# Last-pair rework of the fused AdaLN, attention and FFN kernel: expert products moved to idle PSUM banks, deferred second output half, earlier router matmuls

A Trainium2 kernel in raw Bass, reviewed for correctness before it was run.

## The reference

~~~python
import numpy as np
import jax
import jax.numpy as jnp
def _softmax(x, axis=-1):
    return jax.nn.softmax(x, axis=axis)
def _gelu(x):
    return jax.nn.gelu(x, approximate=True)
def _silu(x):
    return jax.nn.silu(x)
def _sigmoid(x):
    return jax.nn.sigmoid(x)
def _layernorm(x, axis=-1, eps=1e-05):
    m = jnp.mean(x, axis=axis, keepdims=True)
    v = jnp.var(x, axis=axis, keepdims=True)
    return (x - m) / jnp.sqrt(v + eps)
def _scatter_add(tgt, idx, src, axis=0):
    return tgt.at[idx].add(src)
def _segment_sum(src, seg, n):
    return jax.ops.segment_sum(src, seg, n)
kernel_name = 'mk_adaln_attn_ffn_d1_seqx_r4_cca5c3'
def setup_inputs(seed: int=0):
    np.random.seed(seed)
    _w = jnp.asarray
    def _rec_inputs():
        import jax
        import jax.numpy as jnp
        _rk = jax.random.key(seed)
        x = -0.000125 + 0.9999 * jax.random.normal(jax.random.fold_in(_rk, 1), (32, 64, 1024), jnp.float32)
        _lenS = 64 - jax.random.randint(jax.random.fold_in(_rk, 7), (32,), 0, max(1, 64 // 4) + 1, jnp.int32)
        _lenS2 = 64 - jax.random.randint(jax.random.fold_in(_rk, 8), (32,), 0, max(1, 64 // 4) + 1, jnp.int32)
        cond_128 = 0.0061147 + 1.02565 * jax.random.normal(jax.random.fold_in(_rk, 11), (32, 128), jnp.float32)
        fside_S_0 = -0.022604 + 0.987366 * jax.random.normal(jax.random.fold_in(_rk, 12), (64,), jnp.float32)
        return (x, cond_128, fside_S_0)
    x, cond_128, fside_S_0 = _rec_inputs()
    def _L0_cond_setup():
        import jax, jax.numpy as jnp
        import numpy as np
        K = 8
        T = 1.0
        D_EMBD = 128
        IN_C = 64
        OUT_C = 64
        BS = 32
        H = 1024
        HID = 128
        key = jax.random.key(seed)
        ks = jax.random.split(key, 10)
        s = lambda fan_in: 1.0 / np.sqrt(fan_in)
        return {'x': jax.random.normal(ks[0], (BS, IN_C, H), dtype=jnp.float32), 'embedding': jax.random.normal(ks[1], (BS, D_EMBD), dtype=jnp.float32), 'W0': jax.random.normal(ks[2], (D_EMBD, HID), dtype=jnp.float32) * s(D_EMBD), 'b0': jnp.zeros((HID,), dtype=jnp.float32), 'W1': jax.random.normal(ks[3], (HID, HID), dtype=jnp.float32) * s(HID), 'b1': jnp.zeros((HID,), dtype=jnp.float32), 'W2': jax.random.normal(ks[4], (HID, K), dtype=jnp.float32) * s(HID), 'b2': jnp.zeros((K,), dtype=jnp.float32), 'weight': jax.random.normal(ks[5], (K, OUT_C, IN_C, 1), dtype=jnp.float32) * s(IN_C), 'bias_k': jax.random.normal(ks[6], (K, OUT_C), dtype=jnp.float32) * 0.1}
    _L0_cond_all = _L0_cond_setup()
    _L0_cond_in = {k: v for k, v in _L0_cond_all.items() if k in ('W0', 'b0', 'W1', 'b1', 'W2', 'b2', 'weight', 'bias_k')}
    del _L0_cond_all
    def _L0_attn_setup():
        import jax, jax.numpy as jnp
        import numpy as np
        HDC_DIM = 1024
        N_HEADS = 4
        HEAD_DIM = HDC_DIM // N_HEADS
        def _ste_sign(w):
            alpha = jnp.mean(jnp.abs(w), axis=-1, keepdims=True)
            hard = alpha * jnp.sign(w)
            hard = jnp.where(hard == 0, alpha, hard)
            return jax.lax.stop_gradient(hard - w) + w
        key = jax.random.key(seed)
        kx, kq, kk, kv = jax.random.split(key, 4)
        B, T = (4, 512)
        x = jax.random.normal(kx, (B, T, HDC_DIM), dtype=jnp.float32)
        bv_q = jax.random.normal(kq, (N_HEADS, HEAD_DIM), dtype=jnp.float32) * 0.02
        bv_k = jax.random.normal(kk, (N_HEADS, HEAD_DIM), dtype=jnp.float32) * 0.02
        bv_v = jax.random.normal(kv, (N_HEADS, HEAD_DIM), dtype=jnp.float32) * 0.02
        return {'x': x, 'bv_q': bv_q, 'bv_k': bv_k, 'bv_v': bv_v}
    _L0_attn_all = _L0_attn_setup()
    _L0_attn_in = {k: v for k, v in _L0_attn_all.items() if k in ('bv_q', 'bv_k', 'bv_v')}
    del _L0_attn_all
    def _L0_cond2_setup():
        import jax, jax.numpy as jnp
        import numpy as np
        from jax import lax
        N, C_IN, L = (32, 64, 1024)
        C_OUT, K, GROUPS = (64, 9, 4)
        C_DIM, PAD, STRIDE = (128, 4, 1)
        key = jax.random.key(seed)
        k1, k2, k3, k4, k5 = jax.random.split(key, 5)
        x = jax.random.normal(k1, (N, C_IN, L), dtype=jnp.float32)
        c = jax.random.normal(k2, (N, C_DIM), dtype=jnp.float32)
        weight = jax.random.normal(k3, (C_OUT, C_IN // GROUPS, K), dtype=jnp.float32)
        c_weight = jax.random.normal(k4, (C_OUT, C_DIM), dtype=jnp.float32)
        bias = jax.random.normal(k5, (C_OUT,), dtype=jnp.float32)
        return {'x': x, 'c': c, 'weight': weight, 'c_weight': c_weight, 'bias': bias}
    _L0_cond2_all = _L0_cond2_setup()
    _L0_cond2_in = {k: v for k, v in _L0_cond2_all.items() if k in ('weight', 'c_weight')}
    del _L0_cond2_all
    def _L0_ffn_setup():
        import jax, jax.numpy as jnp
        import numpy as np
        IN_F = 1024
        OUT_F = 1024
        RANK = 8
        NUM_EXPERTS = 64
        TOP_K = 16
        ROUTER_DIM = 16
        ALPHA = 32
        SCALING = ALPHA / TOP_K
        BOTTLENECK = NUM_EXPERTS * RANK
        key = jax.random.key(seed)
        ks = jax.random.split(key, 5)
        x = jax.random.normal(ks[0], (4, 1024, IN_F), dtype=jnp.float32)
        bound_a = float(np.sqrt(6.0 / IN_F))
        A_w = jax.random.uniform(ks[1], (BOTTLENECK, IN_F), jnp.float32, -bound_a, bound_a)
        B_w = jax.random.normal(ks[2], (OUT_F, BOTTLENECK), dtype=jnp.float32) * 0.02
        Wq_w = jax.random.normal(ks[3], (ROUTER_DIM, IN_F), dtype=jnp.float32) * 0.02
        keys = jax.random.normal(ks[4], (NUM_EXPERTS, ROUTER_DIM), dtype=jnp.float32) * 0.01
        return {'x': x, 'A_w': A_w, 'B_w': B_w, 'Wq_w': Wq_w, 'keys': keys}
    _L0_ffn_all = _L0_ffn_setup()
    _L0_ffn_in = {k: v for k, v in _L0_ffn_all.items() if k in ('A_w', 'B_w', 'Wq_w', 'keys')}
    del _L0_ffn_all
    return {'x': x, 'cond_128': cond_128, 'fside_S_0': fside_S_0, 'L0_cond_W0': _L0_cond_in['W0'], 'L0_cond_b0': _L0_cond_in['b0'], 'L0_cond_W1': _L0_cond_in['W1'], 'L0_cond_b1': _L0_cond_in['b1'], 'L0_cond_W2': _L0_cond_in['W2'], 'L0_cond_b2': _L0_cond_in['b2'], 'L0_cond_weight': _L0_cond_in['weight'], 'L0_cond_bias_k': _L0_cond_in['bias_k'], 'L0_attn_bv_q': _L0_attn_in['bv_q'], 'L0_attn_bv_k': _L0_attn_in['bv_k'], 'L0_attn_bv_v': _L0_attn_in['bv_v'], 'L0_cond2_weight': _L0_cond2_in['weight'], 'L0_cond2_c_weight': _L0_cond2_in['c_weight'], 'L0_ffn_A_w': _L0_ffn_in['A_w'], 'L0_ffn_B_w': _L0_ffn_in['B_w'], 'L0_ffn_Wq_w': _L0_ffn_in['Wq_w'], 'L0_ffn_keys': _L0_ffn_in['keys']}
def reference(x, cond_128, fside_S_0, L0_cond_W0, L0_cond_b0, L0_cond_W1, L0_cond_b1, L0_cond_W2, L0_cond_b2, L0_cond_weight, L0_cond_bias_k, L0_attn_bv_q, L0_attn_bv_k, L0_attn_bv_v, L0_cond2_weight, L0_cond2_c_weight, L0_ffn_A_w, L0_ffn_B_w, L0_ffn_Wq_w, L0_ffn_keys):
    import jax
    import jax.numpy as jnp
    def _L0_cond_ref(x, embedding, W0, b0, W1, b1, W2, b2, weight, bias_k):
        import jax, jax.numpy as jnp
        import numpy as np
        K = 8
        T = 1.0
        D_EMBD = 128
        IN_C = 64
        OUT_C = 64
        BS = 32
        H = 1024
        HID = 128
        h = jax.nn.gelu(embedding @ W0 + b0, approximate=False)
        h = jax.nn.gelu(h @ W1 + b1, approximate=False)
        att = jax.nn.softmax((h @ W2 + b2) / T, axis=-1)
        agg_w = jnp.einsum('bk,koi->boi', att, weight[..., 0])
        agg_b = att @ bias_k
        out = jnp.einsum('boi,bih->boh', agg_w, x) + agg_b[:, :, None]
        return out
    def _L0_attn_ref(x, bv_q, bv_k, bv_v):
        import jax, jax.numpy as jnp
        import numpy as np
        HDC_DIM = 1024
        N_HEADS = 4
        HEAD_DIM = HDC_DIM // N_HEADS
        def _ste_sign(w):
            alpha = jnp.mean(jnp.abs(w), axis=-1, keepdims=True)
            hard = alpha * jnp.sign(w)
            hard = jnp.where(hard == 0, alpha, hard)
            return jax.lax.stop_gradient(hard - w) + w
        B, T, D = x.shape
        H, HD = (N_HEADS, HEAD_DIM)
        scale = HD ** (-0.5)
        q_bind = _ste_sign(bv_q)
        k_bind = _ste_sign(bv_k)
        v_bind = _ste_sign(bv_v)
        xh = x.reshape(B, T, H, HD)
        Q = xh * q_bind
        K = xh * k_bind
        V = xh * v_bind
        scores = jnp.einsum('bthd,bshd->bhts', Q, K) * scale
        causal = jnp.tril(jnp.ones((T, T), dtype=bool))
        attn = jnp.where(causal, jax.nn.sigmoid(scores * 4.0), 0.0)
        out = jnp.einsum('bhts,bshd->bthd', attn, V)
        return out.reshape(B, T, D)
    def _L0_cond2_ref(x, c, weight, c_weight, bias):
        import jax, jax.numpy as jnp
        import numpy as np
        from jax import lax
        N, C_IN, L = (32, 64, 1024)
        C_OUT, K, GROUPS = (64, 9, 4)
        C_DIM, PAD, STRIDE = (128, 4, 1)
        out = lax.conv_general_dilated(x, weight, window_strides=(STRIDE,), padding=[(PAD, PAD)], dimension_numbers=('NCH', 'OIH', 'NCH'), feature_group_count=GROUPS)
        ctx = jnp.einsum('nd,od->no', c, c_weight)
        out = out + ctx[:, :, None] + bias[None, :, None]
        return out
    def _L0_ffn_ref(x, A_w, B_w, Wq_w, keys):
        import jax, jax.numpy as jnp
        import numpy as np
        IN_F = 1024
        OUT_F = 1024
        RANK = 8
        NUM_EXPERTS = 64
        TOP_K = 16
        ROUTER_DIM = 16
        ALPHA = 32
        SCALING = ALPHA / TOP_K
        BOTTLENECK = NUM_EXPERTS * RANK
        q = jnp.einsum('bsd,rd->bsr', x, Wq_w)
        scores = jnp.einsum('bsr,er->bse', q, keys)
        top_vals, top_idx = jax.lax.top_k(scores, TOP_K)
        top_w = jax.nn.softmax(top_vals, axis=-1)
        gate = jnp.sum(jax.nn.one_hot(top_idx, NUM_EXPERTS, dtype=top_w.dtype) * top_w[..., None], axis=-2)
        z = jnp.einsum('bsd,nd->bsn', x, A_w)
        z = z.reshape(*z.shape[:-1], NUM_EXPERTS, RANK)
        z_gated = (z * gate[..., None]).reshape(*z.shape[:-2], BOTTLENECK)
        out = jnp.einsum('bsn,on->bso', z_gated, B_w) * SCALING
        return out
    x = x + _L0_attn_ref(_L0_cond_ref(x, cond_128, L0_cond_W0, L0_cond_b0, L0_cond_W1, L0_cond_b1, L0_cond_W2, L0_cond_b2, L0_cond_weight, L0_cond_bias_k), L0_attn_bv_q, L0_attn_bv_k, L0_attn_bv_v)
    x = x + _L0_ffn_ref(_L0_cond2_ref(x, cond_128, L0_cond2_weight, L0_cond2_c_weight, fside_S_0), L0_ffn_A_w, L0_ffn_B_w, L0_ffn_Wq_w, L0_ffn_keys)
    return x
_drawn_inputs = setup_inputs
def setup_inputs(seed=0):
    import zlib
    import numpy as np
    out = dict(_drawn_inputs(seed))
    spreads = {'L0_cond_b0': (0.0, 1.752), 'L0_cond_b1': (0.0, 0.61), 'L0_cond_b2': (0.0, 0.554)}
    factors = {'L0_attn_bv_q': 64.0, 'L0_attn_bv_k': 64.0}
    for name, (base, spread) in spreads.items():
        noise = np.random.default_rng([zlib.crc32(name.encode()), seed]).standard_normal(out[name].shape)
        drawn = base * np.exp(spread * noise) if base else spread * noise
        out[name] = jnp.asarray(drawn.astype(out[name].dtype))
    for name, factor in factors.items():
        out[name] = (out[name] * factor).astype(out[name].dtype)
    return out
~~~

## The kernel before

This version passed the check below.

Parts that the change does not touch are left out, as marked.

~~~python
from contextlib import ExitStack
import concourse.bass as bass
from concourse import mybir
F32 = mybir.dt.float32
F32R = mybir.dt.float32r
ALU = mybir.AluOpType
ACT = mybir.ActivationFunctionType
AX = mybir.AxisListType
B, S, D = 32, 64, 1024
P = 128
PAIRS = B // 2
H, HD = 4, 256
Q = 8
M = D // Q
HM = HD // Q
NK = 8
G, GC = 4, 16
TAPS, PAD = 9, 4
E, RANK, TOPK = 64, 8, 16
NB = E * RANK
RD = 16
NT = NB // P
ZW = (NB + RD) // 2
XW = 132
SCALING = 2.0
LOWEST = -3.0e38
ROUTER_AT = (2, 5)
CH = 4
CW = S * S // CH
PACK_P = {"emb_t": B, "w0": P, "w1": P, "w2": NK, "b0": 1, "b1": 1, "bq": 2 * H, "bk": 2 * H, "cw_t": S}
PACK_M = {"wk_t": CW, "wk_n": CW, "b2": NK, "fside": S, "bias_k": S, "keys_t": E}
def columns(pack):
    at, found = 0, {}
    for name, n in pack.items():
        found[name] = slice(at, at + n)
        at += n
    return found
def adaln_attn_ffn_kernel(nc, x, pack_p, pack_m, bv, toep, a_t, b_t, out):
    ctx = ExitStack()
    with ctx:
        def sb(name, shape, dt=F32):
            return ctx.enter_context(nc.sbuf_tensor(name, shape, dt))
        def ps(name, shape):
            return ctx.enter_context(nc.psum_tensor(name, shape, F32))
        def sem(name):
            return ctx.enter_context(nc.semaphore(name))
        agg_n = nc.dram_tensor("agg_n", (B, S * S), F32, kind="Internal").ap()
        agg_t = nc.dram_tensor("agg_t", (B, S * S), F32, kind="Internal").ap()
        bias_d = nc.dram_tensor("bias_d", (B, 2 * S), F32, kind="Internal").ap()
        ident = sb("ident", [P, P])
        ones = sb("ones", [P, P])
        chunk_mask = sb("chunk_mask", [CH * NK, CH])
        mask_st = sb("mask_st", [P, S])
        mask_ts = sb("mask_ts", [P, S])
        a_raw = sb("a_raw", [P, Q, NB + RD])
        b_raw = sb("b_raw", [P, NT, D])
        a_hi = sb("a_hi", [P, Q, NB + RD], F32R)
        a_lo = sb("a_lo", [P, Q, NB + RD], F32R)
        b_hi = sb("b_hi", [P, NT, D], F32R)
        b_lo = sb("b_lo", [P, NT, D], F32R)
        toep_sb = sb("toep_sb", [P, G, 2, P])
        vb = sb("vb", [P, H, HD])
        qk = sb("qk", [P, 2 * H])
# ... lines 64 to 99 left out
        rs = sb("rs", [P, 6, E])
        q_sb = sb("q_sb", [P, RD])
        qT_sb = sb("qT_sb", [RD, P])
        gate = sb("gate", [P, 2, E])
        top8 = sb("top8", [P, 2, 8])
# ... lines 105 to 109 left out
        agg_sb = [c_sb[:].rearrange("p q m -> p (q m)"), o_sb[:].rearrange("p j c -> p (j c)")]
        ps_y = [ps(f"ps_y{i}", [P, 512]) for i in range(2)]
        ps_c = [ps(f"ps_c{i}", [P, 512]) for i in range(2)]
        ps_z = [ps(f"ps_z{i}", [P, 512]) for i in range(2)]
        ps_s = ps("ps_s", [P, 512])
        ps_t = ps("ps_t", [P, 512])
# ... lines 116 to 148 left out
        m_rdy = sem("m_rdy")
        mlo_rdy = sem("mlo_rdy")
        xhi_rdy = sem("xhi_rdy")
        xlo_rdy = sem("xlo_rdy")
        ax_mm = sem("ax_mm")
        r_rdy = sem("r_rdy")
        x1_rdy = sem("x1_rdy")
        xg_in = [sem(f"xg_in{j}") for j in range(2)]
        c_mm = sem("c_mm")
        c_rdy = sem("c_rdy")
        chi_rdy = sem("chi_rdy")
        clo_rdy = sem("clo_rdy")
        z_mm = sem("z_mm")
        q_rdy = sem("q_rdy")
        q_mm = sem("q_mm")
        qT_rdy = sem("qT_rdy")
        rs_mm = sem("rs_mm")
        route = sem("route")
        bm_rdy = sem("bm_rdy")
        exp_rdy = sem("exp_rdy")
        gate_rdy = sem("gate_rdy")
        zg_rdy = sem("zg_rdy")
        t_mm = sem("t_mm")
        zhi_rdy = sem("zhi_rdy")
        zlo_rdy = sem("zlo_rdy")
        o_mm = sem("o_mm")
        o_rdy = sem("o_rdy")
        o_out = [sem(f"o_out{i}") for i in range(2)]
        ROUTE = 9
        def wait(eng, s, value):
            if not (isinstance(value, int) and value <= 0):
                eng.wait_ge(s, value)
        def number(pair):
            return pair[0] * 2 + pair[1]
        def is_first(pair):
            return pair is not None and isinstance(pair[0], int) and number(pair) == 0
        def run(eng, step):
            step((0, 0), None, None)
            step((0, 1), (0, 0), None)
            step((1, 0), (0, 1), (0, 0))
            step((1, 1), (1, 0), (0, 1))
            with eng.Fori(1, PAIRS // 2 - 1) as i:
                step((i + 1, 0), (i, 1), (i, 0))
                step((i + 1, 1), (i + 1, 0), (i, 1))
            last = PAIRS // 2 - 1
            step(None, (last, 1), (last, 0))
            step(None, None, (last, 1))
        block = ctx.enter_context(nc.Block())
        @block.sync
        def _(sp):
            def load_pair(pair):
                n, par = number(pair), pair[1]
                wait(sp, x1_rdy, n * 2 - 2)
                sp.dma_start(x_sb[par][:].rearrange("p h d -> p (h d)"),
                             x[bass.ds(n * P, P), :]).then_inc(x_in[par], 16)
            def load_weights(pair):
                n, par = number(pair), pair[1]
                wait(sp, m_mm, n - 1)
                for dst, src, done in ((wt_sb, agg_t, wt_in), (wn_sb, agg_n, wn_in)):
                    for j in range(2):
                        lo, hi = j * S, (j + 1) * S
                        sp.dma_start(dst[par][lo:hi, lo:hi],
                                     src[bass.ds(n * 2 + j, 1), :].rearrange("a (r c) -> (a r) c", c=S)
                                     ).then_inc(done[par], 16)
            def load_bias(pair):
                n, par = number(pair), pair[1]
                wait(sp, c_rdy, n * 2 - 2)
                sp.dma_start(bias_bc[par][:].rearrange("p b k s -> p (b k s)"),
                             bias_d[bass.ds(n * 2, 2), :].rearrange("(a b) s -> a (b s)", a=1)
                             .to_broadcast([P, 4 * S])).then_inc(bias_in[par], 16)
            def regroup(pair):
                n, par = number(pair), pair[1]
                wait(sp, x1_rdy, n * 2 + 2)
                wait(sp, c_mm, n * 2)
                for j in range(2):
                    for g in range(G):
                        lo = j * S + g * GC
                        sp.dma_start(xg[:, j, g, 0:M + 1],
                                     x1_sb[par][lo:lo + GC, :, 0:M + 1]).then_inc(xg_in[j], 16)
            def store(pair, j):
                n = number(pair)
                wait(sp, o_rdy, n * 2 + 1 + j)
                sp.dma_start(out[bass.ds(n * P, P), j * 512:(j + 1) * 512],
                             o_sb[:, j, :]).then_inc(o_out[j], 16)
# ... lines 233 to 240 left out
            for form, dst, done, acts, steps in ((0, wt_sb, wt_in, 4, 9), (1, wn_sb, wn_in, 5, 10)):
                sp.wait_ge(cond_act, acts)
                sp.wait_ge(cond_dve, steps)
                for b in range(4):
                    par, lo = b // 2, (b % 2) * S
                    sp.dma_start(dst[par][lo:lo + S, lo:lo + S],
                                 agg_sb[form][b:P:B, :]).then_inc(done[par], 16)
                if form == 0:
# ... lines 249 to 260 left out
            def step(a, c, f):
                if f is not None and not is_first(f):
                    store((f[0], 0) if f[1] else (f[0] - 1, 1), 1)
                if c is not None:
                    regroup(c)
                nxt = after(a)
                if nxt is not None and not (isinstance(nxt[0], int) and number(nxt) < 2):
                    load_pair(nxt)
                    load_weights(nxt)
# ... lines 270 to 272 left out
            def after(a):
                if a is None:
                    return None
                return (a[0], 1) if a[1] == 0 else (a[0] + 1, 0)
            step((0, 0), None, None)
            step((0, 1), (0, 0), None)
            step((1, 0), (0, 1), (0, 0))
            step((1, 1), (1, 0), (0, 1))
            with sp.Fori(1, PAIRS // 2 - 2) as i:
                step((i + 1, 0), (i, 1), (i, 0))
                step((i + 1, 1), (i + 1, 0), (i, 1))
            last = PAIRS // 2 - 1
            step((last, 0), (last - 1, 1), (last - 1, 0))
            step(None, (last, 0), (last - 1, 1))
            step(None, (last, 1), (last, 0))
            step(None, None, (last, 1))
            store((last, 1), 1)
            sp.wait_ge(o_out[0], PAIRS * 16)
            sp.wait_ge(o_out[1], PAIRS * 16)
        @block.gpsimd
        def _(pool):
# ... lines 294 to 304 left out
            nc.gpsimd.affine_select(out=chunk_mask[:], in_=chunk_mask[:], compare_op=ALU.is_ge, fill=0.0,
                                    base=NK - 1, pattern=[[NK, CH]], channel_multiplier=-1
                                    ).then_inc(const_step, 1)
            for j, lo in enumerate((0, S)):
                rows = slice(lo, lo + S)
                pool.wait_ge(const_step, 6 + 2 * j)
                nc.gpsimd.affine_select(out=mask_st[rows], in_=mask_st[rows], compare_op=ALU.is_ge, fill=0.0,
# ... lines 312 to 363 left out
                    conv_low(c)
            run(pool, step)
        @block.scalar
        def _(act):
            act.dma_start(pm[:], pack_m).then_inc(pm_in, 16)
            act.wait_ge(const_step, 5)
            nc.scalar.activation(th[:, 0, 0:1], ones[:, 0:1], ACT.Gelu)
            act.wait_ge(pp_in, 16)
            act.wait_ge(cond_mm, 1)
            nc.scalar.activation(h0[:], ps_y[0][:, 0:B], ACT.Gelu, bias=pp[:, cp["b0"]]).then_inc(cond_act, 1)
            nc.scalar.activation(bqk_t[:, 0], bqk, ACT.Abs).then_inc(qk_abs, 1)
            act.wait_ge(cond_mm, 2)
            nc.scalar.activation(h1[:], ps_y[1][:, 0:B], ACT.Gelu, bias=pp[:, cp["b1"]]).then_inc(cond_act, 1)
            act.wait_ge(cond_dve, 3)
            nc.scalar.activation(lg[:, 2, :], lg[:, 1, :], ACT.Exp, accum_out=lgs[:, 1:2]).then_inc(cond_act, 1)
            act.wait_ge(bv_in, 16)
            nc.scalar.activation(kT[:].rearrange("p q m -> p (q m)"), vraw[:].rearrange("p h d -> p (h d)"),
                                 ACT.Abs).then_inc(v_abs, 1)
            for form, bank in ((0, ps_z), (1, ps_c)):
                act.wait_ge(cond_mm, 7 + 2 * form)
                nc.scalar.activation(agg_sb[form][:, 0:512], bank[0][:], ACT.Copy).then_inc(cond_act, 1)
            def split_weights():
                act.wait_ge(a_in, 16)
                nc.scalar.activation(a_hi[:], a_raw[:], ACT.Copy).then_inc(split_hi, 1)
                act.wait_ge(b_in, 16)
                nc.scalar.activation(b_hi[:], b_raw[:], ACT.Copy).then_inc(split_hi, 1)
            def x_high(pair):
                n, par = number(pair), pair[1]
                wait(act, x_in[par], pair[0] * 16 + 16)
                wait(act, ax_mm, n * 2)
                wait(act, xlo_rdy, n)
                nc.scalar.activation(x_hi[:], x_sb[par][:], ACT.Copy).then_inc(xhi_rdy, 1)
            def query_out(pair):
                n = number(pair)
                wait(act, z_mm, n * 2 + 1)
                wait(act, q_mm, n)
                nc.scalar.activation(q_sb[:], ps_z[0][:, ZW - RD:ZW], ACT.Copy).then_inc(q_rdy, 1)
                wait(act, q_mm, n + 1)
                wait(act, rs_mm, n)
                nc.scalar.activation(qT_sb[:], ps_t[0:RD, 0:P], ACT.Copy).then_inc(qT_rdy, 1)
            def router_exp(pair):
                n = number(pair)
                wait(act, route, n * ROUTE + 2)
                nc.scalar.activation(rs[:, 4, :], rs[:, 3, :], ACT.Exp).then_inc(exp_rdy, 1)
            def scores_tanh(pair):
                n = number(pair)
                wait(act, s_mm, n + 1)
                wait(act, c_step, n * 2)
                for j in range(2):
                    rows = slice(j * S, (j + 1) * S)
                    nc.scalar.activation(th[rows], ps_s[rows].rearrange("p (h t) -> p h t", h=H)[:, :, rows],
                                         ACT.Tanh, scale=2.0 * HD ** -0.5).then_inc(th_rdy, 1)
            def m_out(pair):
                n = number(pair)
                wait(act, m_mm, n + 1)
                wait(act, ax_mm, n * 2)
                for j in range(2):
                    rows = slice(j * S, (j + 1) * S)
                    nc.scalar.activation(m_hi[rows, :, rows], ps_s[rows, 0:H * S]
                                         .rearrange("p (h t) -> p h t", h=H), ACT.Copy).then_inc(m_rdy, 1)
            def zt_high(pair):
                n = number(pair)
                wait(act, t_mm, n + 1)
                wait(act, o_mm, n * 2)
                nc.scalar.activation(zt_hi[:].rearrange("p a b -> p (a b)"), ps_t[:],
                                     ACT.Copy).then_inc(zhi_rdy, 1)
            def conv_high(pair):
                n = number(pair)
                wait(act, c_rdy, n * 2 + 2)
                wait(act, z_mm, n * 2)
                nc.scalar.activation(c_hi[:], c_sb[:], ACT.Copy).then_inc(chi_rdy, 1)
            def step(a, c, f):
                if a is not None:
# ... lines 437 to 440 left out
                if a is not None:
                    scores_tanh(a)
                    m_out(a)
                if is_first(a):
                    split_weights()
                if f is not None:
# ... lines 447 to 451 left out
        def _(dve):
# ... lines 453 to 483 left out
            dve.wait_ge(cond_mm, 8)
            nc.vector.tensor_copy(agg_sb[0][:, 512:CW], ps_z[1][:]).then_inc(cond_dve, 1)
            nc.vector.reduce_sum(bqk_a[:], ps_s[:, 2 * S:2 * S + 4 * H].rearrange("p (a h j) -> p a h j", a=2, j=2),
                                 AX.X).then_inc(bind_dve, 1)
# ... lines 488 to 508 left out
            def y_out(pair):
# ... lines 510 to 513 left out
                for j in range(2):
                    wait(dve, y_mm, n * 2 + 1 + j)
                    nc.vector.tensor_tensor(yT[:, 4 * j:4 * j + 4].rearrange("p a (b t) -> p a b t", b=2),
                                            ps_y[j][:].rearrange("p (a b t) -> p a b t", a=4, b=2),
                                            bias, ALU.add).then_inc(y_rdy, 1)
            def bias_mask(pair, j):
# ... lines 520 to 523 left out
            def router(a, f):
                n = number(f)
                at = lambda k: n * ROUTE + k
                scores = ps_t[:, P:P + E]
                wait(dve, rs_mm, n + 1)
                nc.vector.tensor_copy(rs[:, 0, :], scores)
                nc.vector.max(top8[:, 0, :], scores).then_inc(route, 1)
                wait(dve, route, at(1))
                nc.vector.tensor_scalar(rs[:, 3, :], scores, top8[:, 0, 0:1], None,
                                        ALU.subtract).then_inc(route, 1)
                nc.vector.match_replace(rs[:, 1, :], top8[:, 0, :], scores, LOWEST).then_inc(route, 1)
                wait(dve, route, at(3))
                if a is not None:
                    bias_mask(a, 0)
                else:
                    nc.vector.tensor_copy(gate[:, 0, 0:1], top8[:, 0, 0:1])
                nc.vector.max(top8[:, 1, :], rs[:, 1, :]).then_inc(route, 1)
                wait(dve, route, at(4))
                if a is not None:
                    bias_mask(a, 1)
                else:
                    nc.vector.tensor_copy(gate[:, 0, 0:1], top8[:, 0, 0:1])
                nc.vector.match_replace(rs[:, 2, :], top8[:, 1, :], rs[:, 1, :], LOWEST).then_inc(route, 1)
                wait(dve, route, at(5))
                nc.vector.tensor_tensor(rs[:, 5, :], rs[:, 2, :], rs[:, 0, :], ALU.not_equal).then_inc(route, 1)
                wait(dve, exp_rdy, n + 1)
                wait(dve, route, at(6))
                nc.vector.tensor_tensor(gate[:, 0, :], rs[:, 4, :], rs[:, 5, :], ALU.mult).then_inc(route, 1)
                wait(dve, route, at(7))
                nc.vector.reduce_sum(gsum[:, 0:1], gate[:, 0, :], AX.X).then_inc(route, 1)
                wait(dve, route, at(8))
                nc.vector.reciprocal(gsum[:, 1:2], gsum[:, 0:1]).then_inc(route, 1)
                wait(dve, route, at(9))
                nc.vector.tensor_scalar(gate[:, 1, :], gate[:, 0, :], gsum[:, 1:2], SCALING,
                                        ALU.mult, ALU.mult).then_inc(gate_rdy, 1)
                wait(dve, gate_rdy, n + 1)
                wait(dve, t_mm, n)
                e0 = ZW // RANK
                for lo, hi, bank in ((e0, E, 0), (0, e0, 1)):
                    if bank == 1:
                        wait(dve, z_mm, n * 2 + 2)
                    nc.vector.tensor_tensor(
                        zg[:, lo * RANK:hi * RANK].rearrange("p (e r) -> p e r", r=RANK),
                        ps_z[bank][:, 0:(hi - lo) * RANK].rearrange("p (e r) -> p e r", r=RANK),
                        gate[:, 1, lo:hi].unsqueeze(2).to_broadcast([P, hi - lo, RANK]),
                        ALU.mult).then_inc(zg_rdy, 1)
            def masked(pair):
                n = number(pair)
                wait(dve, th_rdy, n * 2 + 2)
                wait(dve, m_mm, n)
                nc.vector.scalar_tensor_tensor(out=attnT[:], in0=th[:], scalar=1.0,
                                               in1=mask_st[:].unsqueeze(1).to_broadcast([P, H, S]),
                                               op0=ALU.add, op1=ALU.mult).then_inc(attn_rdy, 1)
                wait(dve, bm_rdy, n * 2 + 2)
                nc.vector.scalar_tensor_tensor(out=cprod[:], in0=th[:], scalar=1.0,
                                               in1=bm[:].unsqueeze(1).to_broadcast([P, H, S]),
                                               op0=ALU.add, op1=ALU.mult).then_inc(c_step, 1)
                wait(dve, c_step, n * 2 + 1)
                nc.vector.reduce_sum(cvec[:], cprod[:], AX.X).then_inc(c_step, 1)
            def conv_out(pair, j):
                n, par = number(pair), pair[1]
                wait(dve, chi_rdy, n)
                wait(dve, clo_rdy, n)
                wait(dve, c_mm, n * 2 + 1 + j)
                bias = bias_bc[par][:, j, 1, :].rearrange("p (g o) -> p g o", g=G)
                nc.vector.tensor_tensor(
                    c_sb[:, :, j * S:(j + 1) * S].rearrange("p r (g o) -> p r g o", g=G),
                    ps_c[j][:].rearrange("p (g r o) -> p r g o", g=G, r=Q),
                    bias.unsqueeze(1).to_broadcast([P, Q, G, GC]), ALU.add).then_inc(c_rdy, 1)
            def m_low(pair):
                n = number(pair)
                wait(dve, m_rdy, n * 2 + 2)
                wait(dve, ax_mm, n * 2)
                for j in range(2):
                    rows = slice(j * S, (j + 1) * S)
                    nc.vector.tensor_tensor(m_lo[rows, :, rows], ps_s[rows, 0:H * S]
                                            .rearrange("p (h t) -> p h t", h=H),
                                            m_hi[rows, :, rows].bitcast(F32), ALU.subtract).then_inc(mlo_rdy, 1)
            def zt_low(pair):
                n = number(pair)
                wait(dve, zhi_rdy, n + 1)
                wait(dve, o_mm, n * 2)
                nc.vector.tensor_tensor(zt_lo[:].rearrange("p a b -> p (a b)"), ps_t[:],
                                        zt_hi[:].bitcast(F32).rearrange("p a b -> p (a b)"),
                                        ALU.subtract).then_inc(zlo_rdy, 1)
            def attn_out(pair):
                n = number(pair)
                wait(dve, c_step, n * 2 + 2)
                for h in range(H):
                    if h % 2 == 0:
                        wait(dve, ax_mm, n * 2 + 1 + h // 2)
                    nc.vector.scalar_tensor_tensor(
                        out=r_sb[:, h, :], in0=ps_y[h // 2][:, (h % 2) * HD:(h % 2 + 1) * HD],
                        scalar=cvec[:, h:h + 1], in1=vb[:, h, :], op0=ALU.add, op1=ALU.mult).then_inc(r_rdy, 1)
            def residual(pair):
                n, par = number(pair), pair[1]
                wait(dve, r_rdy, n * 4 + 4)
                for j in range(2):
                    wait(dve, o_rdy, n * 2 - 3 + j)
                    ph = slice(4 * j, 4 * j + 4)
                    by_phase = lambda t: t[:].rearrange("p h (q m) -> p q h m", q=Q)[:, ph]
                    nc.vector.tensor_tensor(
                        x1_sb[par][:, ph, j:j + M].rearrange("p q (h m) -> p q h m", h=H),
                        by_phase(r_sb), by_phase(x_sb[par]), ALU.add).then_inc(x1_rdy, 1)
            def final(pair, j):
                n, par = number(pair), pair[1]
                wait(dve, o_mm, n * 2 + 1 + j)
                wait(dve, o_out[j], n * 16)
                nc.vector.tensor_tensor(o_sb[:, j, :].rearrange("p (q m) -> p q m", q=4),
                                        ps_z[j][:].rearrange("p (q m) -> p q m", q=4),
                                        x1_sb[par][:, 4 * j:4 * j + 4, j:j + M], ALU.add).then_inc(o_rdy, 1)
            def step(a, c, f):
                if f is not None and not is_first(f):
                    final((f[0], 0) if f[1] else (f[0] - 1, 1), 1)
                if is_first(c):
                    dve.wait_ge(consts, 2)
                if c is not None:
                    residual(c)
                if a is not None:
                    y_out(a)
                if is_first(f):
                    dve.wait_ge(split_hi, 2)
                    nc.vector.tensor_tensor(b_lo[:], b_raw[:], b_hi[:].bitcast(F32),
                                            ALU.subtract).then_inc(split_lo, 1)
                if f is not None:
                    router(a, f)
                elif a is not None:
                    bias_mask(a, 0)
                    bias_mask(a, 1)
                if is_first(c):
                    split_a(0)
                if a is not None:
                    masked(a)
                if is_first(c):
                    split_a(1)
                if is_first(c):
                    dve.wait_ge(scratch_out, 2 * CH * 16)
                    dve.wait_ge(wt_in[1], 32)
                    dve.wait_ge(wn_in[1], 32)
                if c is not None:
                    conv_out(c, 0)
                if is_first(a):
                    dve.wait_ge(consts, 2)
                if a is not None:
                    m_low(a)
                if f is not None:
                    zt_low(f)
                if c is not None:
                    conv_out(c, 1)
                if a is not None:
                    if is_first(a):
                        dve.wait_ge(v_step, 5)
                    attn_out(a)
                if f is not None:
                    final(f, 0)
            run(dve, step)
            final((PAIRS // 2 - 1, 1), 1)
        @block.tensor
        def _(pe):
            emb = pp[:, cp["emb_t"]]
            pe.wait_ge(pp_in, 16)
            nc.tensor.matmul(ps_y[0][:, 0:B], pp[:, cp["w0"]], emb, start=True, stop=True).then_inc(cond_mm, 1)
            pe.wait_ge(cond_act, 1)
            nc.tensor.matmul(ps_y[1][:, 0:B], pp[:, cp["w1"]], h0[:], start=True, stop=True).then_inc(cond_mm, 1)
            pe.wait_ge(cond_act, 2)
            nc.tensor.matmul(ps_c[0][0:B, 0:NK], h1[:], pp[:, cp["w2"]], start=True, stop=True).then_inc(cond_mm, 1)
# ... lines 690 to 701 left out
            nc.tensor.matmul(ps_s[0:B, S:2 * S], emb, pp[:, cp["cw_t"]], start=True, stop=True).then_inc(cond_mm, 1)
            for form, bank in (("wk_t", ps_z), ("wk_n", ps_c)):
                for j in range(2):
                    at = cm[form].start + j * 512
                    nc.tensor.matmul(bank[j][:], att4[:].rearrange("r c b -> r (c b)"),
                                     pm[:, at:at + 512], start=True, stop=True).then_inc(cond_mm, 1)
            def y_product(pair):
# ... lines 709 to 711 left out
                for j in range(2):
                    wait(pe, r_rdy, n * 4 - 2 + 2 * j)
                    for k in range(4):
                        h, half = 2 * j + k // 2, k % 2
                        last = nc.tensor.matmul(ps_y[j][:, k * P:(k + 1) * P],
                                                x_sb[par][:, h, half * P:(half + 1) * P],
                                                wt_sb[par][:], start=True, stop=True)
# ... lines 719 to 727 left out
                                                yT[:, 2 * h + k, :], start=(k == 0), stop=(k == 1))
                last.then_inc(s_mm, 1)
            def m_product(pair):
                n, par = number(pair), pair[1]
                wait(pe, wn_in[par], pair[0] * 32 + 32)
                wait(pe, attn_rdy, n + 1)
                nc.tensor.matmul(ps_s[:, 0:H * S], wn_sb[par][:], attnT[:].rearrange("p h t -> p (h t)"),
                                 start=True, stop=True).then_inc(m_mm, 1)
            def attn_x(pair):
                n = number(pair)
                wait(pe, xlo_rdy, n + 1)
                wait(pe, m_rdy, n * 2 + 2)
                for h in range(H):
                    for i, (w, m) in enumerate(((m_hi, x_hi), (m_hi, x_lo), (m_lo, x_hi))):
                        if h == 0 and i == 2:
                            wait(pe, mlo_rdy, n * 2 + 2)
                        last = nc.tensor.matmul(ps_y[h // 2][:, (h % 2) * HD:(h % 2 + 1) * HD], w[:, h, :],
                                                m[:, h, :], start=(i == 0), stop=(i == 2))
                    if h % 2:
                        last.then_inc(ax_mm, 1)
            def conv(pair, first, end):
                n = number(pair)
                for jg in range(first, end):
                    j, g = jg // G, jg % G
                    if g == 0:
                        wait(pe, xg_in[j], (n + 1) * G * 16)
                        wait(pe, c_rdy, n * 2 - 1 + j)
                    for k in range(2):
                        last = nc.tensor.matmul(ps_c[j][:, g * P:(g + 1) * P], xg[:, j, g, k:k + M],
                                                toep_sb[:, g, k, :], start=(k == 0), stop=(k == 1))
                    if g == G - 1:
                        last.then_inc(c_mm, 1)
            def z_product(pair):
                n = number(pair)
                wait(pe, chi_rdy, n + 1)
                for part in (1, 0):
                    wait(pe, o_rdy, n * 2 - part)
                    cols = slice(part * ZW, (part + 1) * ZW)
                    bank = ps_z[1 - part][:, 0:ZW]
                    for q in range(Q):
                        nc.tensor.matmul(bank, c_hi[:, q, :], a_hi[:, q, cols], start=(q == 0), stop=False)
                        nc.tensor.matmul(bank, c_hi[:, q, :], a_lo[:, q, cols], start=False, stop=False)
                        if part == 0 and q == ROUTER_AT[0]:
                            wait(pe, q_rdy, n + 1)
                            wait(pe, zlo_rdy, n)
                            nc.tensor.transpose(ps_t[0:RD, 0:P], q_sb[:], ident[:]).then_inc(q_mm, 1)
                        if part == 0 and q == ROUTER_AT[1]:
                            wait(pe, qT_rdy, n + 1)
                            nc.tensor.matmul(ps_t[:, P:P + E], qT_sb[:], pm[0:RD, cm["keys_t"]],
                                             start=True, stop=True).then_inc(rs_mm, 1)
                    if part == 1:
                        wait(pe, clo_rdy, n + 1)
                    for q in range(Q):
                        last = nc.tensor.matmul(bank, c_lo[:, q, :], a_hi[:, q, cols],
                                                start=False, stop=(q == Q - 1))
                    last.then_inc(z_mm, 1)
            def turn(pair):
                n = number(pair)
                wait(pe, zg_rdy, n * 2 + 2)
                for k in range(NT):
                    last = nc.tensor.transpose(ps_t[:, k * P:(k + 1) * P], zg[:, k * P:(k + 1) * P], ident[:])
                last.then_inc(t_mm, 1)
            def out_product(pair, j):
                n = number(pair)
                cols = slice(j * 512, (j + 1) * 512)
                if j == 0:
                    wait(pe, zhi_rdy, n + 1)
                for k in range(NT):
                    nc.tensor.matmul(ps_z[j][:], zt_hi[:, k, :], b_hi[:, k, cols], start=(k == 0), stop=False)
                    nc.tensor.matmul(ps_z[j][:], zt_hi[:, k, :], b_lo[:, k, cols], start=False, stop=False)
                if j == 0:
                    wait(pe, zlo_rdy, n + 1)
                for k in range(NT):
                    last = nc.tensor.matmul(ps_z[j][:], zt_lo[:, k, :], b_hi[:, k, cols],
                                            start=False, stop=(k == NT - 1))
                last.then_inc(o_mm, 1)
            def step(a, c, f):
                if a is not None:
                    y_product(a)
                if is_first(f):
                    pe.wait_ge(split_lo, 2)
                if f is not None:
                    z_product(f)
                if a is not None:
                    scores(a)
                if is_first(c):
                    pe.wait_ge(toep_in, 16)
                if c is not None:
                    conv(c, 0, G)
                if a is not None:
                    m_product(a)
                if f is not None:
                    turn(f)
                if c is not None:
                    conv(c, G, 2 * G)
                if a is not None:
                    if is_first(a):
                        pe.wait_ge(consts, 2)
                    attn_x(a)
                if is_first(f):
                    pe.wait_ge(split_lo, 3)
                if f is not None:
                    out_product(f, 0)
                    out_product(f, 1)
            run(pe, step)
def kernel(**inputs):
    import numpy as np
    import concourse.bacc as bacc
    from concourse.bass_utils import run_bass_kernel_spmd
    inp = {k: np.asarray(v) for k, v in inputs.items()}
    x = inp["x"].reshape(B * S, H, HM, Q).transpose(0, 1, 3, 2).reshape(B * S, D)
    wk = inp["L0_cond_weight"][..., 0]
    def chunks(w):
        return w.reshape(NK, CH, CW).transpose(1, 0, 2).reshape(CH * NK, CW)
    def tile_columns(w):
        return w.reshape(H, HM, 2, 4).transpose(3, 1, 0, 2).reshape(P, 2 * H)
    w = inp["L0_cond2_weight"].reshape(G, GC, GC, TAPS)
    toep = np.zeros((GC, Q, G, 2, Q, GC), w.dtype)
    for q in range(Q):
        p = q + PAD if q < PAD else q - PAD
        for k in range(2):
            for r in range(Q):
                tap = p + Q * k - r
                if 0 <= tap < TAPS:
                    toep[:, q, :, k, r, :] = w[:, :, :, tap].transpose(2, 0, 1)
    small = {
        "emb_t": inp["cond_128"].T,
        "w0": inp["L0_cond_W0"], "b0": inp["L0_cond_b0"].reshape(P, 1),
        "w1": inp["L0_cond_W1"], "b1": inp["L0_cond_b1"].reshape(P, 1),
        "w2": inp["L0_cond_W2"], "b2": np.broadcast_to(inp["L0_cond_b2"], (B, NK)),
        "wk_n": chunks(wk.reshape(NK, S * S)),
        "wk_t": chunks(wk.transpose(0, 2, 1).reshape(NK, S * S)),
        "bias_k": inp["L0_cond_bias_k"],
        "bq": tile_columns(inp["L0_attn_bv_q"]),
        "bk": tile_columns(inp["L0_attn_bv_k"]),
        "cw_t": inp["L0_cond2_c_weight"].T,
        "fside": np.broadcast_to(inp["fside_S_0"], (B, S)),
        "keys_t": inp["L0_ffn_keys"].T,
    }
    def pack(names, rows):
        packed = np.zeros((rows, sum(names.values())), np.float32)
        for name, cols in columns(names).items():
            packed[:small[name].shape[0], cols] = small[name]
        return packed
    arrays = {
        "x": x,
# ... lines 874 to 876 left out
        "toep": toep.reshape(P, G, 2, P),
        "a_t": np.concatenate([inp["L0_ffn_A_w"].T, inp["L0_ffn_Wq_w"].T], 1).reshape(M, Q, NB + RD),
        "b_t": inp["L0_ffn_B_w"].T.reshape(NT, P, M, Q).transpose(1, 0, 3, 2).reshape(P, NT, D),
    }
    arrays = {f"in_{k}": np.ascontiguousarray(v) for k, v in arrays.items()}
    nc = bacc.Bacc("TRN2", target_bir_lowering=False, num_devices=1)
    args = [nc.dram_tensor(k, v.shape, F32, kind="ExternalInput").ap() for k, v in arrays.items()]
    out = nc.dram_tensor("out", (B * S, D), F32, kind="ExternalOutput").ap()
    adaln_attn_ffn_kernel(nc, *args, out)
    r = run_bass_kernel_spmd(nc, [arrays], core_ids=[0])
    got = r.results[0]["out"]
    return got.reshape(B, S, Q, M).transpose(0, 1, 3, 2).reshape(B, S, D)
~~~

## The change

The pipeline's tail is serial: the last pair's expert product must wait until the previous pair's output halves have left `ps_z`. For the last pair the change puts the expert product into `ps_y`, which attention no longer needs, so TensorE can start it at once. The previous pair's second output half is deferred to run behind that product, and VectorE evacuates it after the router. The router's transpose and score matmul also move earlier, to `ROUTER_AT = (1, 3)`.

~~~diff
--- before.py
+++ after.py
@@ -23,9 +23,9 @@
 ZW = (NB + RD) // 2
 XW = 132
 SCALING = 2.0
 LOWEST = -3.0e38
-ROUTER_AT = (2, 5)
+ROUTER_AT = (1, 3)
 CH = 4
 CW = S * S // CH
 PACK_P = {"emb_t": B, "w0": P, "w1": P, "w2": NK, "b0": 1, "b1": 1, "bq": 2 * H, "bk": 2 * H, "cw_t": S}
 PACK_M = {"wk_t": CW, "wk_n": CW, "b2": NK, "fside": S, "bias_k": S, "keys_t": E}
@@ -181,8 +181,12 @@
         def number(pair):
             return pair[0] * 2 + pair[1]
         def is_first(pair):
             return pair is not None and isinstance(pair[0], int) and number(pair) == 0
+        def is_last(pair):
+            return pair is not None and isinstance(pair[0], int) and number(pair) == PAIRS - 1
+        def z_banks(pair):
+            return (ps_y[1], ps_y[0]) if is_last(pair) else (ps_z[1], ps_z[0])
         def run(eng, step):
             step((0, 0), None, None)
             step((0, 1), (0, 0), None)
             step((1, 0), (0, 1), (0, 0))
@@ -396,9 +400,9 @@
             def query_out(pair):
                 n = number(pair)
                 wait(act, z_mm, n * 2 + 1)
                 wait(act, q_mm, n)
-                nc.scalar.activation(q_sb[:], ps_z[0][:, ZW - RD:ZW], ACT.Copy).then_inc(q_rdy, 1)
+                nc.scalar.activation(q_sb[:], z_banks(pair)[1][:, ZW - RD:ZW], ACT.Copy).then_inc(q_rdy, 1)
                 wait(act, q_mm, n + 1)
                 wait(act, rs_mm, n)
                 nc.scalar.activation(qT_sb[:], ps_t[0:RD, 0:P], ACT.Copy).then_inc(qT_rdy, 1)
             def router_exp(pair):
@@ -558,14 +562,14 @@
                                         ALU.mult, ALU.mult).then_inc(gate_rdy, 1)
                 wait(dve, gate_rdy, n + 1)
                 wait(dve, t_mm, n)
                 e0 = ZW // RANK
-                for lo, hi, bank in ((e0, E, 0), (0, e0, 1)):
-                    if bank == 1:
+                for lo, hi, part in ((e0, E, 1), (0, e0, 0)):
+                    if part == 0:
                         wait(dve, z_mm, n * 2 + 2)
                     nc.vector.tensor_tensor(
                         zg[:, lo * RANK:hi * RANK].rearrange("p (e r) -> p e r", r=RANK),
-                        ps_z[bank][:, 0:(hi - lo) * RANK].rearrange("p (e r) -> p e r", r=RANK),
+                        z_banks(f)[part][:, 0:(hi - lo) * RANK].rearrange("p (e r) -> p e r", r=RANK),
                         gate[:, 1, lo:hi].unsqueeze(2).to_broadcast([P, hi - lo, RANK]),
                         ALU.mult).then_inc(zg_rdy, 1)
             def masked(pair):
                 n = number(pair)
@@ -632,9 +636,9 @@
                 nc.vector.tensor_tensor(o_sb[:, j, :].rearrange("p (q m) -> p q m", q=4),
                                         ps_z[j][:].rearrange("p (q m) -> p q m", q=4),
                                         x1_sb[par][:, 4 * j:4 * j + 4, j:j + M], ALU.add).then_inc(o_rdy, 1)
             def step(a, c, f):
-                if f is not None and not is_first(f):
+                if f is not None and not is_first(f) and not is_last(f):
                     final((f[0], 0) if f[1] else (f[0] - 1, 1), 1)
                 if is_first(c):
                     dve.wait_ge(consts, 2)
                 if c is not None:
@@ -646,8 +650,10 @@
                     nc.vector.tensor_tensor(b_lo[:], b_raw[:], b_hi[:].bitcast(F32),
                                             ALU.subtract).then_inc(split_lo, 1)
                 if f is not None:
                     router(a, f)
+                if is_last(f):
+                    final((f[0], 0), 1)
                 elif a is not None:
                     bias_mask(a, 0)
                     bias_mask(a, 1)
                 if is_first(c):
@@ -760,11 +766,14 @@
             def z_product(pair):
                 n = number(pair)
                 wait(pe, chi_rdy, n + 1)
                 for part in (1, 0):
-                    wait(pe, o_rdy, n * 2 - part)
+                    if is_last(pair):
+                        pe.wait_ge(r_rdy, 4 * PAIRS)
+                    else:
+                        wait(pe, o_rdy, n * 2 - part)
                     cols = slice(part * ZW, (part + 1) * ZW)
-                    bank = ps_z[1 - part][:, 0:ZW]
+                    bank = z_banks(pair)[part][:, 0:ZW]
                     for q in range(Q):
                         nc.tensor.matmul(bank, c_hi[:, q, :], a_hi[:, q, cols], start=(q == 0), stop=False)
                         nc.tensor.matmul(bank, c_hi[:, q, :], a_lo[:, q, cols], start=False, stop=False)
                         if part == 0 and q == ROUTER_AT[0]:
@@ -789,8 +798,10 @@
                 last.then_inc(t_mm, 1)
             def out_product(pair, j):
                 n = number(pair)
                 cols = slice(j * 512, (j + 1) * 512)
+                if is_last(pair):
+                    pe.wait_ge(o_rdy, n * 2 - 1 + j)
                 if j == 0:
                     wait(pe, zhi_rdy, n + 1)
                 for k in range(NT):
                     nc.tensor.matmul(ps_z[j][:], zt_hi[:, k, :], b_hi[:, k, cols], start=(k == 0), stop=False)
@@ -807,8 +818,10 @@
                 if is_first(f):
                     pe.wait_ge(split_lo, 2)
                 if f is not None:
                     z_product(f)
+                if is_last(f):
+                    out_product((f[0], 0), 1)
                 if a is not None:
                     scores(a)
                 if is_first(c):
                     pe.wait_ge(toep_in, 16)
@@ -827,8 +840,9 @@
                 if is_first(f):
                     pe.wait_ge(split_lo, 3)
                 if f is not None:
                     out_product(f, 0)
+                if f is not None and (a is not None or is_last(f)):
                     out_product(f, 1)
             run(pe, step)
 def kernel(**inputs):
     import numpy as np
~~~

## The check

The check is the build for the chip, then a run in the instruction-level simulator with its race detector on. The run must end, and the outputs must be finite and agree with the reference within bounds. The ways it can end:

A. it passes
B. a data race: two accesses to the same memory (SBUF, PSUM or DRAM) that nothing orders, a PSUM bank conflict among them
C. a semaphore race: a wait that different increments can meet, or an increment or clear that is not ordered with a wait and can change what the wait sees
D. deadlock or hang: instructions wait on each other for ever, whether the build finds the cycle, the simulator stops, or the run times out
E. NaN or inf turns up in an output or on the way
F. wrong values: finite, but they differ from the reference by more than the check allows
G. a read of memory that was never written or still holds another tile's data, or an access out of bounds
H. the build refuses the kernel: no space, an operand or instruction that the hardware rules do not allow, or a check of the builder such as low-precision accumulation
I. the chip stops the program with an error

## The review, before the run

**PSUM banks of the last pair.** `z_banks` returns `(ps_z[1], ps_z[0])` for other pairs. That equals the old `ps_z[1 - part]`, and the `zg` loop's parts 1 and 0 match the old banks 0 and 1. For pair 15, part 1 goes to `ps_y[0]` and part 0 to `ps_y[1]`. `query_out` reads index 1, the same bank.
- The last readers of `ps_y` are the `attn_out` instructions of pair 15. Four increments over 16 pairs give 64, so `pe.wait_ge(r_rdy, 4 * PAIRS)` covers them. Safe.
- ScalarE reads `ps_y[0]` while TensorE writes `ps_y[1]`. These are different banks.

**Deferred output half.** In step (None, (7,1), (7,0)), `a` is None and `f` is not last, so only half 0 runs and `o_mm` reaches 29. The last step issues `out_product((7,0), 1)` after `z_product`, giving 30, then 31 and 32.
- `zt_high` of pair 15 waits for `o_mm` 30, so `zt_hi` is not overwritten early.
- `ps_z[0]` is rewritten after `o_rdy` 29 and `ps_z[1]` after 30, through `pe.wait_ge(o_rdy, n * 2 - 1 + j)`. Both match the `final` reads.
- `final((7,0), 1)` waits for `o_mm` 30 and `o_out[1]` 224, which is 14 stores of 16. The store waits for `o_rdy` 30. The order of `o_rdy` is 29, 30, 31, 32, as before.
- No cycle: `z_product` of pair 15 needs `chi_rdy`, `r_rdy`, `clo_rdy`, `q_rdy`, `qT_rdy` and `zlo_rdy`, none of which needs `o_mm` 30.

**ROUTER_AT.** The waits travel with the instructions and their producers depend only on part 1 and earlier work (for `zlo_rdy`, the previous pair's). No deadlock.

**Symbolic pairs.** `is_last` needs a Python int. Pair 15 as `f` occurs only in the unrolled final step, so all engines agree.

**VectorE step: least trust.** The old chain was `if f is not None: router(a, f)` / `elif a is not None: bias_mask ...`. The new `if is_last(f): final(...)` stands between them, so the `elif` now belongs to `is_last(f)`. Whenever `a` is present and `f` is not last, `bias_mask(a, 0)` and `bias_mask(a, 1)` run again. `router` has already issued both when `f` is present. The doubled steps are pairs 2 to 15 as `a`, 14 steps and 28 extra instructions.

Counting `bm_rdy`: pair 0 leaves 2 and pair 1 leaves 4. At pair 2 the router's masks bring it to 6 and the extra ones to 8. `masked` waits `wait(dve, bm_rdy, n * 2 + 2)`, which is 6 and is met without the extra writes. At pair 3 the wait is for 8, met before that step starts. By pair 15 the count before the step is 56 against a wait of 32. The semaphore no longer orders anything.

`cprod` reads all of `bm` right after the extra masks wrote it, with only the `attnT` instruction between.
- `wait(dve, th_rdy, ...)` leads back through `scores` to `y_out`, which precedes the router.
- `m_mm` n belongs to the previous pair.
- The router's `route` and `gate_rdy` waits cover its own masks, and so the write after write, but not the extra ones.

So a VectorE write and a later VectorE read of `bm` have no semaphore between them. The Trainium skill's VectorE page says the pipeline drain does not make a same-engine read after write safe. The rest of the kernel agrees, since it waits on VectorE's own increments everywhere, for example `c_step` between `cprod` and `reduce_sum`. A race detector should report this at pair 2.

**Values.** The body of `bias_mask` is not shown. It appears to rebuild `bm` from the mask and bias, so a second run would store the same numbers. With no race report the outputs would be right. `bias_bc` is reloaded only after a later `c_rdy`, so the extra reads are covered.

**Build and memory.** There are no new tensors, shapes or dtypes. Eight one-bank PSUM tensors remain.

Chances: A 16%, B 73%, C 4%, D 2%, E 0.5%, F 2.5%, G 1%, H 0.5%, I 0.5%.

Forecast: B.

## The result

The version failed with a data race.

~~~text
RaceCondition: Single-core race (core 0)
READ(bm) without proper synchronization with prior op WRITE(bm) which is DVE instruction #75, but this READ is only synchronized with DVE instructions through #72.
Prior Instruction I-875 : DVE TensorTensor out=[dt.float32@bm_set:[[64, 64], [1, 64]]] in=[dt.float32@mask_ts_set:[[64, 64], [1, 64]], dt.float32@bias_bc0_set:[[256, 64], [1, 64]]] op=AluOpType.mult  update:S[bm_rdy]++1
Current Instruction I-881 : DVE TensorScalarPtr wait:S[bm_rdy]>=6 out=[dt.float32@cprod_set:[[256, 128], [1, 256]]] in=[dt.float32@th_set:[[256, 128], [1, 256]], 1, dt.float32@bm_set:[[64, 128], [0, 4], [1, 64]]] op0=AluOpType.add reverse0=False op1=AluOpType.mult reverse1=False apply_transpose=False is_tensor_scalar_addr=False is_scalar_tensor_tensor=True is_tensor_tensor_scan=False negate_second_output=False  update:S[c_step]++1
~~~

## The repair

A later version passed the same check. Against the failing version:

~~~diff
--- before.py
+++ after.py
@@ -645,23 +645,23 @@
                     residual(c)
                 if a is not None:
                     y_out(a)
                 if is_first(f):
                     dve.wait_ge(split_hi, 2)
                     nc.vector.tensor_tensor(b_lo[:], b_raw[:], b_hi[:].bitcast(F32),
                                             ALU.subtract).then_inc(split_lo, 1)
                 if f is not None:
                     router(a, f)
-                if is_last(f):
-                    final((f[0], 0), 1)
                 elif a is not None:
                     bias_mask(a, 0)
                     bias_mask(a, 1)
+                if is_last(f):
+                    final((f[0], 0), 1)
                 if is_first(c):
                     split_a(0)
                 if a is not None:
                     masked(a)
                 if is_first(c):
                     split_a(1)
                 if is_first(c):
                     dve.wait_ge(scratch_out, 2 * CH * 16)
                     dve.wait_ge(wt_in[1], 32)
~~~

## Which parts matter

Each of these was run through the same check:

- only the part of the repair at lines 654 to 655 (from `if is_last(f):`) of the failing version: deadlocked ("DeadlockException: Deadlock detected! / simulate(): machine quiescent with 5 timeline(s) still parked — deadlock: /   core 0 I-2317: parked on SemWait { wait: SyncWait { sync_type: semaphore, id: 97, ant_name: Some("barrier_Pool_Activation_PE_DVE_SP_release"), wait_mode: sem_ge_imm, wait_value: Some(1), wait_reg: None }, receive_overhead_ns: 4 }")
- only the part of the repair at lines 659 to 659 (from `if is_first(c):`) of the failing version: failed with a data race, as before

## Why

**The fault.** The chain in the VectorE `step` used to be `if f is not None: router(a, f)` followed by `elif a is not None:` with the two `bias_mask` calls. The change put `if is_last(f): final((f[0], 0), 1)` between them, so the `elif` now belongs to `is_last(f)`.

`is_last(f)` holds only in the final step, where `a` is None. In every other step that has an `a`, the masks are therefore issued. Where `f` is present too, `router(a, f)` has already issued both of them.

**The arithmetic.** Pairs 0 and 1 have no `f`, so each issues its masks once, and `bm_rdy` stands at 4. The third step, `step((1, 0), (0, 1), (0, 0))`, is the first with both `a` and `f`, and its `a` is pair 2. The masks inside `router` bring `bm_rdy` to 6, and the extra pair brings it to 8.

`masked` waits `wait(dve, bm_rdy, n * 2 + 2)`, which is 6 for pair 2. The router's own masks meet that value, so the wait says nothing about the extra writes.

This is what the tool prints. The reader writes `cprod` under `wait:S[bm_rdy]>=6`. The earlier writer is a TensorTensor into `bm` that carries `update:S[bm_rdy]++1` and reads `bias_bc0`, the buffer for pairs with parity 0.

VectorE is known to be complete only through #72, while the write is #75. One reading fits. If #72 is the gate instruction behind `gate_rdy`, the two `zg` products are #73 and #74, and #75 is the first extra mask. This is an inference, since the numbered listing is not printed and the body of `bias_mask` is left out.

**The repair.** It puts the `elif` directly behind `router(a, f)` again and moves `if is_last(f): final(...)` below it. The two halves were run apart.

- Removing only the misplaced `if is_last(f):` and its `final` gave a deadlock and no race report. This half cures the race, because the `elif` binds to `if f is not None` again and the second pair of masks is no longer issued. The count of `bm_rdy` again equals what `masked` waits for.
- Adding only the second `if is_last(f):` block before `if is_first(c):` left the race as it was, because the `elif` was still attached to the first one.

The second half is still needed. The top of `step` skips pair 14's second half when `is_last(f)`, so without the moved `final` that half is never evacuated. `o_rdy` then receives 31 increments in all, and the last `store((last, 1), 1)` on the sync engine waits for 32.

In code order that store stands before the end of the sync engine's block. By this count, the other engines reach the closing barrier and wait there for the sync engine, which waits for an increment that no line issues. The deadlock message names only a waiter on the barrier's release semaphore, so the stuck store rests on the count.

Moving `final` below the masks changes no order in the last step, since `a` is None there. The repair removes the unordered writes; it does not merely silence the check.

The new banks for the last pair, the deferred output half, the waits on `r_rdy` and `o_rdy` and `ROUTER_AT = (1, 3)` stay as they were in the version that passed. They have no part in the fault.

## On a chip

Probably no wrong values, only wasted VectorE time (not run): by the tool's operand list and the shown waits, the extra masks write the same product of `mask_ts` and `bias_bc0` over bytes that the router's masks had already finished. The Trainium skill's "VectorE: DVE Perf Modes" reports stale same-engine reads without a semaphore, but also that one intervening VectorE instruction removed them, and the `attnT` instruction stands between. What is lost on either machine is the guarantee, because `bm_rdy` runs ahead of its waits.

## The review in hindsight

The review was right and named the exact cause. The step that decided it was reading the rebinding: "so the `elif` now belongs to `is_last(f)`". It then counted `bm_rdy` to 8 at pair 2 against a wait of 6, and predicted a report at pair 2. The tool's `bm_rdy>=6` agrees.

It also closed the other paths that might have ordered the write. It traced `th_rdy`, `m_mm`, `route` and `gate_rdy`, and saw that the last two cover only the router's own masks.

One flaw lies in its use of the drain rule. It cited the page for the unsafe read after write and noted that "only the `attnT` instruction" lies between. It did not say that the same page reports one intervening VectorE instruction as enough to remove the stale read. That leaves the forecast for the checker intact, but it matters for harm on a chip.

## What to carry to other kernels

When an `if` is inserted above an existing `elif` or `else`, work out afresh which condition that branch now negates, and list the steps in which it newly runs. If a doubled instruction increments a semaphore, recount: an absolute wait met by the first copy orders nothing about the second, and the surplus carries into later trips for as long as nothing clears the semaphore. Identical values do not excuse an unordered rewrite before the race detector. When the stray block is taken out, check that its own work is still issued elsewhere, since dropping it here led to a deadlock.
